# A change to a kernel

A Trainium2 kernel in Tile. Each change is traced through the code before it is run; then its result is given, and at the end why.

## The inputs

The reference program's inputs, by name, type and shape:

~~~text
x: float32 [4, 56, 56, 96]
L0_conv_norm_w: float32 [96]
L0_conv_norm_b: float32 [96]
L0_conv_in_w: float32 [384, 96]
L0_conv_out_w: float32 [96, 192]
L0_conv_ssm_dtw: float32 [4, 192, 12]
L0_conv_ssm_dtb: float32 [4, 192]
L0_conv_ssm_xw: float32 [4, 44, 192]
L0_conv_ssm_Alog: float32 [4, 192, 16]
L0_conv_ssm_D: float32 [4, 192]
L0_conv_dir_w: float32 [4]
L0_conv_norm2_w: float32 [96]
L0_conv_norm2_b: float32 [96]
L0_conv_ffn_w1: float32 [384, 96]
L0_conv_ffn_b1: float32 [384]
L0_conv_ffn_w2: float32 [96, 384]
L0_conv_ffn_b2: float32 [96]
L1_conv_dw_w: float32 [96, 1, 3, 3]
L1_conv_dw_b: float32 [96]
L1_conv_bn1_g: float32 [96]
L1_conv_bn1_b: float32 [96]
L1_conv_bn1_m: float32 [96]
L1_conv_bn1_v: float32 [96]
L1_conv_pw_w: float32 [96, 96]
L1_conv_pw_b: float32 [96]
L1_conv_bn2_g: float32 [96]
L1_conv_bn2_b: float32 [96]
L1_conv_bn2_m: float32 [96]
L1_conv_bn2_v: float32 [96]
L1_conv_ln_g: float32 [96]
L1_conv_ln_b: float32 [96]
L1_conv_in_proj_w: float32 [384, 96]
L1_conv_conv_w: float32 [192, 1, 3, 3]
L1_conv_conv_b: float32 [192]
L1_conv_x_proj_w: float32 [4, 38, 192]
L1_conv_dt_w: float32 [4, 192, 6]
L1_conv_dt_b: float32 [4, 192]
L1_conv_A_logs: float32 [768, 16]
L1_conv_Ds: float32 [768]
L1_conv_out_norm_g: float32 [192]
L1_conv_out_norm_b: float32 [192]
L1_conv_out_proj_w: float32 [96, 192]
L1_conv_fus_w: float32 [96, 192]
L1_conv_fus_b: float32 [96]
L1_conv_fus_ln_g: float32 [96]
L1_conv_fus_ln_b: float32 [96]
L2_attn_Wqkv: float32 [96, 288]
L2_attn_bqkv: float32 [288]
L2_attn_Wff: float32 [96, 96]
L2_attn_bff: float32 [96]
L2_ffn_W1: float32 [384, 96]
L2_ffn_b1: float32 [384]
L2_ffn_W2: float32 [96, 384]
L2_ffn_b2: float32 [96]
L3_attn_Wqkv: float32 [96, 288]
L3_attn_bqkv: float32 [288]
L3_attn_Wff: float32 [96, 96]
L3_attn_bff: float32 [96]
L3_ffn_W1: float32 [384, 96]
L3_ffn_b1: float32 [384]
L3_ffn_W2: float32 [96, 384]
L3_ffn_b2: float32 [96]
~~~

## The kernel

This version passes the check below. Parts that the changes do not touch are left out, as marked.

~~~python
from contextlib import ExitStack
from itertools import chain
import numpy as np
import concourse.bass as bass
import concourse.tile as tile
from concourse import mybir
from concourse._compat import with_exitstack
from concourse.masks import make_identity
F32 = mybir.dt.float32
F16 = mybir.dt.float16
BF16 = mybir.dt.bfloat16
F8 = mybir.dt.float8e5
# ... lines 13 to 16 left out
HS = 56
L = HS * HS
C = 96
DI = 192
NS = 16
NE = 2
NG = 3
NQ = 4
NT = 112
CW = 448
CR = CW // HS
NCW = L // CW
# ... lines 29 to 39 stand in the diff
    def __init__(self, rows):
        self.rows, self.parts, self.at, self.n = rows, [], {}, 0
    def add(self, name, a):
        a = np.asarray(a)
        a = a.reshape(a.shape[0], -1)
        if a.shape[0] < self.rows:
            a = np.concatenate([a, np.zeros((self.rows - a.shape[0], a.shape[1]), a.dtype)], 0)
        self.at[name] = (self.n, a.shape[1])
        self.parts.append(a)
        self.n += a.shape[1]
    def array(self):
        return np.ascontiguousarray(np.concatenate(self.parts, 1))
# ... lines 52 to 54 left out
def lay_out(i):
    i = {k: np.asarray(v) for k, v in i.items()}
    c96, c128, w96, w128, q96, q128 = Cols(C), Cols(128), Cols(C), Cols(128), Cols(C), Cols(128)
    p0, p1 = "L0_conv_", "L1_conv_"
    for n in ("norm_w", "norm_b", "norm2_w", "norm2_b", "ffn_b2"):
        c96.add("0" + n, i[p0 + n][:, None])
    for n in (
        "dw_b bn1_g bn1_b bn1_m bn1_v pw_b bn2_g bn2_b bn2_m bn2_v ln_g ln_b fus_b fus_ln_g fus_ln_b"
    ).split():
        c96.add("1" + n, i[p1 + n][:, None])
    c96.add("1dw_w", i[p1 + "dw_w"].reshape(C, 9))
    for l in "23":
        c96.add(l + "bq", i[f"L{l}_attn_bqkv"][:C, None])
        c96.add(l + "bff", i[f"L{l}_attn_bff"][:, None])
        c96.add(l + "b2", i[f"L{l}_ffn_b2"][:, None])
        c128.add(l + "b1", i[f"L{l}_ffn_b1"].reshape(3, 128).T)
# ... lines 71 to 80 left out
    wd = np.zeros((2, 4, 128, WD), np.float32)
    for l, (xw, dw, db, al, dd) in enumerate(scan):
        r = RANK[l]
        for k in range(4):
# ... lines 85 to 89 left out
            wt = np.zeros((128, C), np.float32)
            for e in range(NE):
                wt[64 * e + 32 : 64 * e + 32 + r] = dw[k].T[:, C * e : C * e + C]
            bias = np.zeros((128, NE), np.float32)
# ... lines 94 to 104 left out
    ):
        c128.add(n + "a", v[:128])
        c128.add(n + "b", v[128:])
    w96.add("0in", _in_blocks(i[p0 + "in_w"].T))
    w96.add("1in", _in_blocks(i[p1 + "in_proj_w"].T))
    w96.add("0w1", i[p0 + "ffn_w1"].T)
# ... lines 111 to 119 left out
    for l in "23":
        w96.add(l + "qkv", i[f"L{l}_attn_Wqkv"])
        w96.add(l + "ff", i[f"L{l}_attn_Wff"])
        q96.add(l + "w1", i[f"L{l}_ffn_W1"].T)
        q128.add(l + "w2", i[f"L{l}_ffn_W2"].T.reshape(3, 128, C).transpose(1, 0, 2))
    bqkv = np.stack([i[f"L{l}_attn_bqkv"] for l in "23"])
    cols = {"c96": c96, "c128": c128, "w96": w96, "w128": w128, "q96": q96, "q128": q128}
    arrays = {"x": np.ascontiguousarray(i["x"]).reshape(NB, L, C), "bqkv": bqkv, "wd": wd}
    arrays.update({k: v.array() for k, v in cols.items()})
    return arrays, {k: v.at for k, v in cols.items()}
class Net:
    def __init__(self, ctx, tc, aps, at, out):
        self.tc, self.nc, self.aps, self.at, self.out = tc, tc.nc, aps, at, out
        pool = lambda name, **kw: ctx.enter_context(tc.tile_pool(name=name, **kw))
        self.const = pool("const", bufs=1)
        self.big = pool("big", bufs=1)
        self.psum = pool("psum", bufs=1, space=bass.MemoryType.PSUM)
        self.dram = pool("dram", bufs=1, space=bass.MemoryType.DRAM)
        self.setup()
        self.dg = None
        self.U = [self.big.tile([C, L], F32, name=f"U{e}") for e in range(NE)]
        self.Y = [self.big.tile([C, L], F32, name=f"Y{e}") for e in range(NE)]
        self.sp = pool("scan", bufs=2)
        self.wp = pool("work", bufs=2)
        d = lambda name, *shape: [self.dram.tile(list(shape), F32, name=f"{name}{i}") for i in range(NB)]
# ... lines 145 to 151 stand in the diff
        a, n = self.at[group][name]
        return self.tiles[group][:, a : a + n]
    def fold(self, name, w, g=None):
        nc = self.nc
        n = w.shape[1]
        o = self.const.tile([C, n], F32, name=name)
        if g is not None:
            nc.vector.tensor_scalar_mul(o, w, g)
            w = o
        ps = self.ps()
        nc.tensor.matmul(ps[:C, :n], self.avg96, w, start=True, stop=True)
        nc.vector.tensor_tensor(o, w, ps[:C, :n], ALU.subtract)
        return o
    def fold_bias(self, name, w, b, extra=None):
        nc = self.nc
        o = self.const.tile([128, 3], F32, name=name)
        ps = self.ps()
        for m in range(3):
            nc.tensor.matmul(ps[:, m : m + 1], w[:, 128 * m : 128 * m + 128], b, start=True, stop=True)
        if extra is None:
# ... lines 172 to 175 left out
    def small(self, name, rows, cols, *terms):
        nc = self.nc
        o = self.const.tile([rows, cols], F32, name=name)
        ps = self.ps()
        for i, (a, b) in enumerate(terms):
            nc.tensor.matmul(ps[:rows, :cols], a, b, start=i == 0, stop=i == len(terms) - 1)
        nc.vector.tensor_copy(o, ps[:rows, :cols])
        return o
    def setup(self):
        nc, tc, const = self.nc, self.tc, self.const
        par = self.par
        self.tiles = {}
        for g in ("c96", "c128", "w128"):
            t = const.tile(list(self.aps[g].shape), F32, name=g)
            nc.scalar.dma_start(t, self.aps[g])
            self.tiles[g] = t
        self.qkv = const.tile([C + 1, 2, 3 * C], F32, name="qkv")
        for n in range(2):
            nc.scalar.dma_start(self.qkv[C : C + 1, n, :], self.aps["bqkv"][n : n + 1, :])
        self.ident = const.tile([128, 128], F32, name="ident")
# ... lines 196 to 204 left out
        self.avg96 = const.tile([C, C], F32, name="avg96")
        nc.vector.memset(self.avg96, 1.0 / C)
        self.cen96 = const.tile([C, C], F32, name="cen96")
        nc.vector.tensor_tensor(self.cen96, self.ident[:C, :C], self.avg96, ALU.subtract)
        self.avg192 = const.tile([128, 1], F32, name="avg192")
# ... lines 210 to 216 left out
        self.eps = {}
        for e in (1e-5, 1e-6):
            self.eps[e] = const.tile([128, 1], F32, name=f"eps{int(1e6 * e + 0.5)}")
# ... lines 220 to 239 left out
        self.cscale = const.tile([128, 4], F32, name="cscale")
        nc.vector.memset(self.cscale, 1.0)
        nc.vector.tensor_copy(self.cscale[:NS], w[:NS])
        self.skip = []
# ... lines 244 to 256 left out
        for n, bias in (("bn1", "1dw_b"), ("bn2", "1pw_b")):
# ... lines 258 to 261 left out
            nc.vector.tensor_tensor(s, s, par("c96", f"1{n}_g"), ALU.mult)
            nc.vector.tensor_tensor(t, par("c96", bias), par("c96", f"1{n}_m"), ALU.subtract)
            nc.vector.tensor_tensor(t, t, s, ALU.mult)
            nc.vector.tensor_tensor(t, t, par("c96", f"1{n}_b"), ALU.add)
            bn[n] = (s, t)
        self.bn1 = bn["bn1"]
        self.w1q = const.tile([C, 2, 3, 128], F8, name="w1q")
        self.w2q = const.tile([128, 2, 3, C], F8, name="w2q")
        self.b1q = const.tile([128, 2, 3], F32, name="b1q")
        self.b2q = const.tile([C, 2], F32, name="b2q")
        with tc.tile_pool(name="stage", bufs=1) as st:
# ... lines 273 to 278 left out
            for n, l in enumerate("23"):
                t = st.tile([128, 3], F8, name="b1s")
                nc.vector.tensor_copy(t, par("c128", l + "b1"), saturate=False)
                nc.vector.tensor_copy(self.b1q[:, n, :], t)
                t = st.tile([C, 1], F8, name="b2s")
                nc.vector.tensor_copy(t, par("c96", l + "b2"), saturate=False)
                nc.vector.tensor_copy(self.b2q[:, n : n + 1], t)
            t = st.tile(list(self.aps["w96"].shape), F32, name="w96")
            nc.scalar.dma_start(t, self.aps["w96"])
            self.tiles["w96"] = t
            c96 = lambda n: par("c96", n)
            self.in_w = [
                self.fold("in0", par("w96", "0in"), c96("0norm_w")),
                self.fold("in1", par("w96", "1in"), c96("1ln_g")),
            ]
            self.in_b = [
                self.fold_bias("inb0", par("w96", "0in"), c96("0norm_b")),
                self.fold_bias("inb1", par("w96", "1in"), c96("1ln_b")),
            ]
            self.w1 = self.fold("w1", par("w96", "0w1"), c96("0norm2_w"))
            self.b1 = self.fold_bias("b1", par("w96", "0w1"), c96("0norm2_b"), par("c128", "0b1"))
            self.wff = const.tile([C, 2, C], F32, name="wff")
            self.wqt = const.tile([C, 2, C], F32, name="wqt")
            for n, l in enumerate("23"):
                f = st.tile([C, 3 * C], F32, name="qkvf")
                w = par("w96", l + "qkv")
                ps = self.ps()
                nc.tensor.matmul(ps[:C, : 3 * C], self.avg96, w, start=True, stop=True)
                nc.vector.tensor_tensor(self.qkv[:C, n], w, ps[:C, : 3 * C], ALU.subtract)
                ps = self.ps()
                nc.tensor.transpose(ps[:C, :C], self.qkv[:C, n, :C], self.ident[:C, :C])
                nc.vector.tensor_copy(self.wqt[:, n], ps[:C, :C])
                nc.vector.tensor_copy(self.wff[:, n], par("w96", l + "ff"))
            s2, t2 = bn["bn2"]
            t = st.tile([C, C], F32, name="pws")
            nc.vector.tensor_scalar_mul(t, par("w96", "1pw"), s2)
            self.wc = self.small("wc", C, C, (t, par("w96", "1fa")))
            self.bf = self.small("bf", C, 1, (par("w96", "1fa"), t2))
            nc.vector.tensor_tensor(self.bf, self.bf, c96("1fus_b"), ALU.add)
            out = par("w96", "1out")
            self.wyg, self.wyb = [], []
            for n, s in (("a", slice(0, 128)), ("b", slice(128, DI))):
                rows = s.stop - s.start
                y = self.small("wy" + n, rows, C, (out[:, s], par("w96", "1fb")))
                for l, p in ((self.wyg, "1g"), (self.wyb, "1b")):
                    t = const.tile([rows, C], F32, name="w" + p + n)
                    nc.vector.tensor_scalar_mul(t, y, par("c128", p + n)[:rows])
                    l.append(t)
# ... lines 327 to 406 stand in the diff
        return ps
    def scans(self):
        nc, sp = self.nc, self.sp
        chunks = []
        for l in range(2):
            for i in range(NB):
                for n, (orient, rev) in enumerate(ORDER):
                    for step in range(NCS):
                        ch = Step()
                        ch.l, ch.i, ch.orient, ch.rev, ch.step = l, i, orient, rev, step
                        ch.k = 2 * orient + rev if l == 0 else orient + 2 * rev
                        ch.c = NCS - 1 - step if rev else step
# ... lines 419 to 440 stand in the diff
            b = self.spread_b(ch, q)
            v = sp.tile([128, NG, CS], F32, name="v", bufs=3)
            ahead = NQ * e + q not in OWN
            if ahead:
                nc.gpsimd.tensor_tensor(v[:, 2], ch.du[e][:, 2], ch.cb[q][:, 1], ALU.mult)
            return b, v, ahead
        nxt = begin(0)
        das = [decay(0, g) for g in range(NG)]
# ... lines 449 to 480 stand in the diff
                if g == 2 and ch.step < NCS - 1:
# ... lines 482 to 497 stand in the diff
            self.y = self.psum.tile([128, 512], F32, tag="y", name="y", bufs=1)[:, :CS]
        for n, g in enumerate((0, 1, 2, 2)):
            nc.tensor.matmul(
                self.y[32 * n : 32 * n + 32], self.four, hc[:, g], start=q == 0 or n == 3, stop=n == 3,
# ... lines 502 to 524 stand in the diff
        blocks = [slice(q * NT, (q + 1) * NT) for q in range(4)]
# ... lines 526 to 560 stand in the diff
        return t
    def diagonals(self, *weights):
        t = self.wp.tile([128, 9, 192], F32, name="dg", bufs=1)
        out, n = [], 0
        for w in weights:
            p = w.shape[0]
# ... lines 567 to 572 stand in the diff
    def conv(self, diag, win, lo, *parts):
        taps = [4, 0, 1, 2, 3, 5, 6, 7, 8]
        for n, tap in enumerate(taps):
            dy, dx = tap // 3 - 1, tap % 3 - 1
            x0, x1 = max(0, -dx), min(HS, HS - dx)
            for ps, r0, rows in parts:
                o = ps.rearrange("p (a b) -> p a b", b=HS)
                a, e = max(r0, -dy), min(r0 + rows, HS - dy)
                self.nc.tensor.matmul(
# ... lines 582 to 589 stand in the diff
        self.nc.sync.dma_start(
# ... lines 591 to 617 stand in the diff
        w2 = par("w128", "0w2").rearrange("p (m c) -> p m c", m=3)
        def part(c):
            s = slice(c * CW, (c + 1) * CW)
# ... lines 621 to 774 stand in the diff
                    return
# ... lines 776 to 809 stand in the diff
        else:
            nc.vector.tensor_tensor(self.g, self.g, ps, ALU.add)
    def attention(self, n):
        nc = self.nc
        m = C + 1
        def step(rows, *terms):
            ps = self.ps()[:rows, :C]
            nc.tensor.matmul(ps, *terms, start=True, stop=True)
# ... lines 818 to 872 stand in the diff
    shape, dtype = inputs["x"].shape, inputs["x"].dtype
    data, at = lay_out(inputs)
    nc = _bacc.Bacc("TRN2", target_bir_lowering=False, num_devices=1)
    arrays, aps = {}, {}
    for name, a in data.items():
        arrays[f"in_{name}_dram"] = a
        aps[name] = nc.dram_tensor(
            f"in_{name}_dram", a.shape, mybir.dt.from_np(a.dtype), kind="ExternalInput"
        ).ap()
    out = nc.dram_tensor("out_0_dram", (NB, L, C), mybir.dt.from_np(dtype), kind="ExternalOutput").ap()
    with tile.TileContext(nc) as tc:
        tile_net(tc, aps, at, out)
    r = _run(nc, [arrays], core_ids=[0])
    return r.results[0]["out_0_dram"].reshape(shape)
~~~

## The check

Each version is built for the chip and then run in the instruction-level simulator with its race detector on. The run must end, and the outputs must be finite and agree with the reference within bounds. A version can fail by a data race, a semaphore race, a deadlock, NaN or inf, wrong values, a read of memory that it has not written, or a refusal by the build. The simulator fills memory that was never written with NaN and refuses most reads of bytes that still belong to an earlier tile. Tile gives a tile its slot at its first write; tiles of one tag take their slots in the order in which the code first writes them, while other ready work may be reordered; a deadlock over slots is found when the kernel is built.

## Change 1, to the kernel above

~~~diff
--- before.py
+++ after.py
@@ -29,11 +29,13 @@
 CS = 448
 NCS = L // CS
 RANK = (12, 6)
-NW = 10
-NWIN = 2
-UNITS = 4 * NCS * NE * NG * NQ
-OWN = (5, 6)
-LAST = NE * NG * NQ
+NW = 13
+NWIN = 3
+OWN = (4, 5)
+FULL = 4 * NCS * NE * NQ - 13
+TURNS = (150, 150, 150, 150, 150, 220, 220, 220)
+BANKS = 2
+DEPTH = 3
 ORDER = ((0, 0), (0, 1), (1, 0), (1, 1))
 WD = NE * 128 + C + NE + NE * NQ * NG
 class Cols:
@@ -145,7 +147,7 @@
         self.xd, self.xrd = d("x", C, L), d("xr", C, L)
         self.ud, self.zd, self.yd, self.md = d("u", DI, L), d("z", DI, L), d("y", DI, L), d("m", DI, L)
     def ps(self):
-        return self.psum.tile([128, 512], F32, tag="ps", name="ps", bufs=3)
+        return self.psum.tile([128, 512], F32, tag="ps", name="ps", bufs=BANKS)
     def w(self, rows=128):
         return self.wp.tile([128, CW], F32, tag="w", name="w", bufs=NW)[:rows]
     def par(self, group, name):
@@ -327,80 +329,118 @@
     def in_order(self, a, orient, lo, n):
         a = a.rearrange("p (h w) -> p w h" if orient else "p (h w) -> p h w", w=HS)
         return a[:, lo // HS : (lo + n) // HS, :]
+    def pp(self):
+        return self.psum.tile([128, 512], F32, tag="pp", name="pp", bufs=1)[:, :CS]
     def project_step(self, ch):
+        ch.ps = self.pp()
+        for e in range(NE):
+            self.nc.tensor.matmul(
+                ch.ps.rearrange("p (a b) -> p a b", b=HS), ch.par.wx[:, e],
+                self.in_order(self.U[e], ch.orient, ch.c * CS, CS), start=e == 0, stop=e == NE - 1,
+            )
+    def parameters(self, ch):
         nc, sp = self.nc, self.sp
-        l, i, k = ch.l, ch.i, ch.k
         if ch.first:
             for n in range(4):
                 a = slice(n * L // 4, (n + 1) * L // 4)
                 for e in range(NE):
-                    nc.sync.dma_start(self.U[e][:, a], self.ud[i][C * e : C * e + C, a])
+                    nc.sync.dma_start(self.U[e][:, a], self.ud[ch.i][C * e : C * e + C, a])
         if ch.step == 0:
+            self.p = p = Step()
             wd = sp.tile([128, WD], F32, name="wd")
-            nc.sync.dma_start(wd, self.aps["wd"][l, k])
+            nc.sync.dma_start(wd, self.aps["wd"][ch.l, ch.k])
             a = NE * 128
-            self.wx = wd[:C, :a].rearrange("p (e m) -> p e m", e=NE)
-            self.wt = wd[:, a : a + C]
+            p.wx = wd[:C, :a].rearrange("p (e m) -> p e m", e=NE)
+            p.wt = wd[:, a : a + C]
             a += C
-            self.dtb = wd[:C, a : a + NE]
-            na = sp.tile([128, NE, NQ, NG], F32, name="na")
-            nc.scalar.activation(na.rearrange("p e q g -> p (e q g)"), wd[:, a + NE :], AF.Exp)
-            nc.gpsimd.tensor_scalar_mul(na, na, -1.0)
-            self.na = na
-            self.carry = sp.tile([128, NE, NQ, NG], F32, name="carry")
-        ch.na, ch.carry, ch.wt, ch.dtb = self.na, self.carry, self.wt, self.dtb
-        ps = self.ps()[:, :CS]
-        for e in range(NE):
-            nc.tensor.matmul(
-                ps.rearrange("p (a b) -> p a b", b=HS), self.wx[:, e],
-                self.in_order(self.U[e], ch.orient, ch.c * CS, CS), start=e == 0, stop=e == NE - 1,
-            )
+            p.dtb = wd[:C, a : a + NE]
+            p.alog = wd[:, a + NE :]
+            p.na = sp.tile([128, NE, NQ, NG], F32, name="na")
+            p.carry = sp.tile([128, NE, NQ, NG], F32, name="carry")
+        ch.par = self.p
+    def rows(self, ch):
+        nc, sp, p = self.nc, self.sp, ch.par
+        if ch.step == 0:
+            na = p.na.rearrange("p e q g -> p (e q g)")
+            nc.scalar.activation(na, p.alog, AF.Exp)
+            nc.vector.tensor_scalar_mul(na, na, -1.0)
         ch.cf = sp.tile([128, CS], F32, name="cf")
-        if l == 0:
-            nc.scalar.activation(ch.cf, ps, AF.Copy, scale=self.cscale[:, k : k + 1])
+        if ch.l == 0:
+            nc.scalar.activation(ch.cf, ch.ps, AF.Copy, scale=self.cscale[:, ch.k : ch.k + 1])
         else:
-            nc.scalar.copy(ch.cf, ps)
+            nc.scalar.copy(ch.cf, ch.ps)
+    def step_sizes(self, ch):
+        nc = self.nc
         ch.cd = self.dram.tile([2 * NS, CS], F32, tag="cd", name="cd", bufs=3)
         nc.sync.dma_start(ch.cd, ch.cf[: 2 * NS])
-    def step_sizes(self, ch):
-        nc, sp = self.nc, self.sp
-        r = RANK[ch.l]
-        ch.dtc, ch.dd = [], []
-        ps = [self.ps()[:C, :CS] for e in range(NE)]
+        self.step_size(ch, 0)
+    def step_size(self, ch, e):
+        rows = slice(64 * e + 32, 64 * e + 32 + RANK[ch.l])
+        ch.ps = self.pp()[:C]
+        self.nc.tensor.matmul(ch.ps, ch.par.wt[rows], ch.cf[rows], start=True, stop=True)
+    def softplus(self, ch):
         for e in range(NE):
-            rows = slice(64 * e + 32, 64 * e + 32 + r)
-            nc.tensor.matmul(ps[e], ch.wt[rows], ch.cf[rows], start=True, stop=True)
-        for e in range(NE):
-            dt = sp.tile([C, CS], F32, name="dtc")
-            nc.scalar.activation(dt, ps[e], AF.Softplus, bias=ch.dtb[:, e : e + 1])
-            d = self.dram.tile([2, C, CS], F32, tag="dd", name="dd", bufs=4)
-            nc.sync.dma_start(d[0], dt)
+            if e:
+                self.step_size(ch, e)
+            dt = self.sp.tile([C, CS], F32, name="dtc")
+            self.nc.scalar.activation(dt, ch.ps, AF.Softplus, bias=ch.par.dtb[:, e : e + 1])
             ch.dtc.append(dt)
-            ch.dd.append(d)
     def times_u(self, ch, e):
-        nc = self.nc
         du = self.sp.tile([C, CS], F32, name="duc")
-        nc.gpsimd.tensor_tensor(
+        self.nc.gpsimd.tensor_tensor(
             du.rearrange("p (a b) -> p a b", b=HS),
             ch.dtc[e].rearrange("p (a b) -> p a b", b=HS),
             self.in_order(self.U[e], ch.orient, ch.c * CS, CS),
             ALU.mult,
         )
-        nc.sync.dma_start(ch.dd[e][1], du)
-    def spread(self, ch, e):
-        for n, l in ((0, ch.dt), (1, ch.du)):
-            t = self.sp.tile([128, NG, CS], F32, name="dt" if n == 0 else "du")
-            for s in range(4):
-                self.nc.sync.dma_start(
-                    t[32 * s : 32 * s + 32], ch.dd[e][n].rearrange("(g d) t -> d g t", d=32)
-                )
-            l.append(t)
+        ch.duc.append(du)
+    def park(self, l, t):
+        d = self.dram.tile([C, CS], F32, tag="dd", name="dd", bufs=8)
+        self.nc.sync.dma_start(d, t)
+        l.append(d)
+    def spread(self, l, d, name):
+        t = self.sp.tile([128, NG, CS], F32, name=name)
+        for s in range(4):
+            self.nc.sync.dma_start(t[32 * s : 32 * s + 32], d.rearrange("(g d) t -> d g t", d=32))
+        l.append(t)
     def fetch(self, ch, q):
         t = self.sp.tile([128, 2, CS], F32, name="cb", bufs=6)
         rows = ch.cd.rearrange("(k n) t -> n k t", k=2)
         for s in range(4):
             self.nc.sync.dma_start(t[32 * s : 32 * s + 32], rows[q + 4 * s].partition_broadcast(32))
         ch.cb.append(t)
+    def prepare(self, ch, follow, r):
+        if r == 0:
+            self.spread(ch.du, ch.dud[1], "du")
+            self.spread(ch.dt, ch.dtd[1], "dt")
+            self.fetch(ch, 3)
+        if follow is None:
+            return
+        if r == 0:
+            self.rows(follow)
+        elif r == 1:
+            self.step_sizes(follow)
+        elif r == 2:
+            self.softplus(follow)
+        elif r == 3:
+            self.times_u(follow, 0)
+            for e in range(NE):
+                self.park(follow.dtd, follow.dtc[e])
+        elif r == 4:
+            self.times_u(follow, 1)
+            self.park(follow.dud, follow.duc[0])
+            self.spread(follow.dt, follow.dtd[0], "dt")
+        elif r == 5:
+            self.park(follow.dud, follow.duc[1])
+            self.spread(follow.du, follow.dud[0], "du")
+        if r > 4:
+            self.fetch(follow, r - 5)
+    def prepare_ahead(self, far, r):
+        if far is not None:
+            if r == 5:
+                self.parameters(far)
+            elif r == 7:
+                self.project_step(far)
     def spread_b(self, ch, q):
         ps = self.psum.tile([128, 512], F32, tag="b", name="b", bufs=1)[:, :CS]
         self.nc.tensor.matmul(ps, self.sel[:, q], ch.cf, start=True, stop=True)
@@ -419,22 +459,23 @@
                         ch.first = n == 0 and step == 0
                         ch.skip = n == 0
                         ch.last = n == 3 and step == NCS - 1
-                        ch.dt, ch.du, ch.cb = [], [], []
+                        for n_ in ("dt", "du", "cb", "dtc", "duc", "dtd", "dud"):
+                            setattr(ch, n_, [])
                         chunks.append(ch)
-        ch = chunks[0]
-        self.project_step(ch)
-        self.step_sizes(ch)
-        self.times_u(ch, 0)
-        self.spread(ch, 0)
-        self.times_u(ch, 1)
-        for q in range(3):
-            self.fetch(ch, q)
+        first, second = chunks[:2]
+        self.parameters(first)
+        self.project_step(first)
+        for r in range(8):
+            self.prepare(Step(), first, r) if r else self.rows(first)
+        self.parameters(second)
+        self.project_step(second)
         rounds = [(ch, e, q) for ch in chunks for e in range(NE) for q in range(NQ)]
         nexts = dict(zip(chunks, chunks[1:]))
+        afters = dict(zip(chunks, chunks[2:]))
         def decay(n, g):
             ch, e, q = rounds[n]
             da = self.psum.tile([128, 512], F32, tag="da", name="da", bufs=3)[:, :CS]
-            nc.scalar.activation(da, ch.dt[e][:, g], AF.Exp, scale=ch.na[:, e, q, g : g + 1])
+            nc.scalar.activation(da, ch.dt[e][:, g], AF.Exp, scale=ch.par.na[:, e, q, g : g + 1])
             return da
         def begin(n):
             ch, e, q = rounds[n]
@@ -449,32 +490,24 @@
         late = None
         for n, (ch, e, q) in enumerate(rounds):
             r = NQ * e + q
-            follow = nexts.get(ch)
-            if r == 0:
-                self.spread(ch, 1)
-                self.fetch(ch, 3)
-            if follow is not None:
-                if r == 3:
-                    self.project_step(follow)
-                elif r == 4:
-                    self.step_sizes(follow)
-                    self.times_u(follow, 0)
-                elif r == 5:
-                    self.spread(follow, 0)
-                    self.times_u(follow, 1)
-                if r > 4:
-                    self.fetch(follow, r - 5)
             way = slice(None, None, -1) if ch.rev else slice(None)
             end = 0 if ch.rev else CS - 1
             b, v, ahead = nxt
-            at = ch.carry[:, e, q]
+            at = ch.par.carry[:, e, q]
             for g in range(2 if ahead else 3):
                 nc.vector.tensor_tensor(v[:, g], ch.du[e][:, g], b, ALU.mult)
             more = n + 1 < len(rounds)
             if more:
                 nxt = begin(n + 1)
+            self.prepare(ch, nexts.get(ch), r)
+            yield "C", n, r
+            self.prepare_ahead(afters.get(ch), r)
+            if late is not None and late[2] == 0 and n > 1:
+                self.keep_sums(*rounds[n - 2])
             for g in range(NG):
                 da, das[g] = das[g], None
+                if g == 2:
+                    yield "F", n, r
                 nc.vector.tensor_tensor_scan(
                     v[:, g, way], da[:, way], v[:, g, way], at[:, g : g + 1] if ch.step else 0.0, ALU.mult, ALU.add
                 )
@@ -482,16 +515,14 @@
                     nc.scalar.copy(at.unsqueeze(2), v[:, :, end : end + 1])
                 if more:
                     das[g] = decay(n + 1, g)
-                if g < 2:
-                    yield ch
             hc = sp.tile([128, NG, CS], F32, name="hc")
             nc.gpsimd.tensor_tensor(hc, v, ch.cb[q][:, 0].unsqueeze(1).to_broadcast([128, NG, CS]), ALU.mult)
             if late is not None:
                 self.add_up(*late)
             late = (ch, e, q, hc)
-            yield ch
         self.add_up(*late)
-        yield None
+        self.keep_sums(ch, e, q)
+        yield "C", len(rounds), 0
     def add_up(self, ch, e, q, hc):
         nc = self.nc
         if q == 0:
@@ -502,23 +533,22 @@
             )
         if q < NQ - 1:
             return
+        o = self.y[:C].rearrange("p (a b) -> p a b", b=HS)
+        a, w = (self.U[e], self.skip[ch.l][:, e]) if ch.skip else (self.Y[e], self.ident[:C, :C])
+        nc.tensor.matmul(o, w, self.in_order(a, ch.orient, ch.c * CS, CS), start=False, stop=True)
+    def keep_sums(self, ch, e, q):
         y = self.in_order(self.Y[e], ch.orient, ch.c * CS, CS)
-        o = self.y[:C].rearrange("p (a b) -> p a b", b=HS)
-        if ch.skip:
-            u = self.in_order(self.U[e], ch.orient, ch.c * CS, CS)
-            nc.tensor.matmul(o, self.skip[ch.l][:, e], u, start=False, stop=True)
-        else:
-            nc.tensor.matmul(o, self.ident[:C, :C], y, start=False, stop=True)
-        nc.scalar.copy(y, o)
+        self.nc.scalar.copy(y, self.y[:C].rearrange("p (a b) -> p a b", b=HS))
         if ch.last:
-            nc.sync.dma_start(self.yd[ch.i][C * e : C * e + C], self.Y[e])
+            self.nc.sync.dma_start(self.yd[ch.i][C * e : C * e + C], self.Y[e])
     def factor(self, x):
-        nc = self.nc
-        xc = self.ps()
-        nc.tensor.matmul(xc[:C, :CW], self.cen96, x, start=True, stop=True)
-        sq = self.w(C)
-        nc.scalar.activation(sq, xc[:C, :CW], AF.Square)
-        return sq, xc[:C, :CW]
+        xc = self.ps()[:C, :CW]
+        self.nc.tensor.matmul(xc, self.cen96, x, start=True, stop=True)
+        return xc
+    def squares(self, xc):
+        sq = self.w(xc.shape[0])
+        self.nc.scalar.activation(sq, xc, AF.Square)
+        return sq
     def spread_factor(self, eps, *terms):
         nc = self.nc
         ps = self.ps()
@@ -526,35 +556,51 @@
         for q, b in enumerate(blocks):
             for n, (sq, avg) in enumerate(terms):
                 nc.tensor.matmul(ps[:NT, q : q + 1], sq[:, b], avg, start=n == 0, stop=n == len(terms) - 1)
-        rs = self.wp.tile([NT, 4], F32, name="rs", bufs=2)
+        yield "F0"
+        rs = self.wp.tile([NT, 4], F32, name="rs", bufs=6)
         nc.scalar.activation(rs, ps[:NT, :4], AF.Identity, bias=self.eps[eps][:NT])
         nc.gpsimd.tensor_tensor(rs, rs, self.power[:NT], ALU.pow)
+        yield "C1"
         ps = self.ps()[:C, :CW]
         for q, b in enumerate(blocks):
             nc.tensor.matmul(
                 ps[:, b], rs[:, q : q + 1].to_broadcast([NT, C]), self.ident[:NT, :NT], start=True, stop=True
             )
         return ps
+    def normed(self, eps, x, held, out=None):
+        xc = self.factor(x)
+        yield "F0"
+        sq = self.squares(xc)
+        yield "C1"
+        f = yield from self.spread_factor(eps, (sq, self.avg96[:, :1]))
+        yield f"C{held}"
+        out = self.w(C) if out is None else out
+        self.nc.vector.tensor_tensor(out, x, f, ALU.mult)
+        return out
     def project(self, l, i, xr, s):
         nc = self.nc
         b = self.in_b[l]
         d = (self.ud, self.md)[l][i]
-        tiles = []
-        for m in range(3):
-            ps = self.ps()[:, :CW]
-            nc.tensor.matmul(ps, self.in_w[l][:, 128 * m : 128 * m + 128], xr, start=True, stop=True)
-            t = self.w()
-            if m == 0:
-                nc.scalar.activation(t, ps, AF.Identity, bias=b[:, 0:1])
-                nc.sync.dma_start(d[:128, s], t)
-            elif m == 1:
-                nc.scalar.activation(t, ps, AF.Silu, bias=b[:, 1:2])
-                nc.sync.dma_start(self.zd[i][:128, s], t)
-            else:
-                nc.scalar.activation(t[64:], ps[64:], AF.Silu, bias=b[64:, 2:3])
-                nc.sync.dma_start(self.zd[i][128:, s], t[64:])
-                nc.scalar.activation(t[:64], ps[:64], AF.Identity, bias=b[:64, 2:3])
-                nc.sync.dma_start(d[128:, s], t[:64])
+        yield "C2"
+        ps = []
+        for m in (1, 2):
+            ps.append(self.ps()[:, :CW])
+            nc.tensor.matmul(ps[-1], self.in_w[l][:, 128 * m : 128 * m + 128], xr, start=True, stop=True)
+        yield "C1"
+        t = [self.w(), self.w()]
+        nc.scalar.activation(t[0], ps[0], AF.Silu, bias=b[:, 1:2])
+        nc.scalar.activation(t[1][64:], ps[1][64:], AF.Silu, bias=b[64:, 2:3])
+        nc.scalar.activation(t[1][:64], ps[1][:64], AF.Identity, bias=b[:64, 2:3])
+        p = self.ps()[:, :CW]
+        nc.tensor.matmul(p, self.in_w[l][:, :128], xr, start=True, stop=True)
+        yield "F0"
+        nc.sync.dma_start(self.zd[i][:128, s], t[0])
+        nc.sync.dma_start(self.zd[i][128:, s], t[1][64:])
+        nc.sync.dma_start(d[128:, s], t[1][:64])
+        t = self.w()
+        nc.scalar.activation(t, p, AF.Identity, bias=b[:, 0:1])
+        yield "C0"
+        nc.sync.dma_start(d[:128, s], t)
     def get(self, d, rows, s):
         t = self.w(rows)
         self.nc.sync.dma_start(t, d[:, s])
@@ -567,6 +613,7 @@
             d = t[:p, :, n : n + p]
             for tap in range(9):
                 self.nc.gpsimd.tensor_scalar_mul(d[:, tap], self.ident[:p, :p], w[:, tap : tap + 1])
+                yield "F0"
             out.append(d)
             n += p
         return out
@@ -582,8 +629,8 @@
                     o[:, a - r0 : e - r0, x0:x1], diag[:, tap], win[:, a + dy - lo : e + dy - lo, x0 + dx : x1 + dx],
                     start=n == 0, stop=n == 8,
                 )
-            if n % 3 == 2:
-                yield
+            if n % 2 and n < 8:
+                yield "C1"
     def window(self, d, rows, c):
         lo, hi = max(0, CR * c - 1), min(HS, CR * c + CR + 1)
         t = self.wp.tile([128, CR + 2, HS], F32, name="win", bufs=NWIN)[:rows]
@@ -591,27 +638,38 @@
             t[:, : hi - lo].rearrange("p a b -> p (a b)"), d[:, lo * HS : hi * HS]
         )
         return t, lo
+    def overlap(self, part, n, depth):
+        live, c = [], 0
+        while live or c < n:
+            if self.slot == "C" and c < n and len(live) < depth:
+                live.append([part(c), "C0", 0])
+                c += 1
+            for g in list(live):
+                new = int(g[1][1:])
+                if g[1][0] == self.slot and sum(h[2] for h in live) - g[2] + new <= BANKS:
+                    g[1], g[2] = next(g[0], None), new
+                    if g[1] is None:
+                        live.remove(g)
+            yield
     def load(self, i):
         nc = self.nc
         def part(c):
             s = slice(c * CW, (c + 1) * CW)
             t = self.w(NT)[:, : 4 * C].rearrange("q (t c) -> q t c", t=4)
             nc.sync.dma_start(t, self.aps["x"][i, s].rearrange("(t q) c -> q t c", q=NT))
+            yield "C0"
+            yield "C1"
             ps = self.ps()[:C, :CW]
             for q in range(4):
                 nc.tensor.transpose(ps[:, q * NT : (q + 1) * NT], t[:, q, :], self.ident[:NT, :NT])
+            yield "F0"
             x = self.w(C)
             nc.scalar.copy(x, ps)
+            yield "C1"
             nc.sync.dma_start(self.xd[i][:, s], x)
-            yield
-            sq, _ = self.factor(x)
-            yield
-            f = self.spread_factor(1e-6, (sq, self.avg96[:, :1]))
-            xr = self.w(C)
-            nc.vector.tensor_tensor(xr, x, f, ALU.mult)
-            yield
-            self.project(0, i, xr, s)
-        yield from overlap(part, NCW)
+            xr = yield from self.normed(1e-6, x, 0)
+            yield from self.project(0, i, xr, s)
+        yield from self.overlap(part, NCW, DEPTH)
     def middle(self, i):
         nc = self.nc
         par = self.par
@@ -621,154 +679,191 @@
             d, z = self.yd[i], self.zd[i]
             ya, yb, za, zb = self.get(d[:128], 128, s), self.get(d[128:], 64, s), self.get(z[:128], 128, s), self.get(z[128:], 64, s)
             x = self.get(self.xd[i], C, s)
+            yield "C0"
+            yield "C1"
             nc.vector.tensor_tensor(ya, ya, za, ALU.mult)
             nc.vector.tensor_tensor(yb, yb, zb, ALU.mult)
-            yield
             ps = self.ps()[:C, :CW]
             nc.tensor.matmul(ps, par("w128", "0outa"), ya, start=True, stop=False)
             nc.tensor.matmul(ps, par("w128", "0outb")[:64], yb, start=False, stop=True)
+            yield "C1"
             nc.vector.tensor_tensor(x, x, ps, ALU.add)
-            yield
-            sq, _ = self.factor(x)
-            yield
-            f = self.spread_factor(1e-6, (sq, self.avg96[:, :1]))
-            xr = self.w(C)
-            nc.vector.tensor_tensor(xr, x, f, ALU.mult)
-            yield
-            g = []
-            for m in range(3):
-                ps = self.ps()[:, :CW]
-                nc.tensor.matmul(ps, self.w1[:, m * 128 : (m + 1) * 128], xr, start=True, stop=True)
+            xr = yield from self.normed(1e-6, x, 1)
+            g, ps = [], [self.ps()[:, :CW]]
+            nc.tensor.matmul(ps[0], self.w1[:, :128], xr, start=True, stop=True)
+            yield "C0"
+            g.append(self.w())
+            nc.scalar.activation(g[0], ps[0], AF.Gelu, bias=self.b1[:, :1])
+            yield "C2"
+            for m in (1, 2):
+                ps.append(self.ps()[:, :CW])
+                nc.tensor.matmul(ps[m], self.w1[:, m * 128 : (m + 1) * 128], xr, start=True, stop=True)
+            yield "C0"
+            for m in (1, 2):
                 g.append(self.w())
-                nc.scalar.activation(g[m], ps, AF.Gelu, bias=self.b1[:, m : m + 1])
-            yield
+                nc.scalar.activation(g[m], ps[m], AF.Gelu, bias=self.b1[:, m : m + 1])
+            yield "C1"
             ps = self.ps()[:C, :CW]
             for m in range(3):
                 nc.tensor.matmul(ps, w2[:, m, :], g[m], start=m == 0, stop=m == 2)
+            yield "C1"
             nc.vector.scalar_tensor_tensor(x, ps, par("c96", "0ffn_b2"), x, ALU.add, ALU.add)
             nc.sync.dma_start(self.xd[i][:, s], x)
-            yield
-            sq, _ = self.factor(x)
-            yield
-            f = self.spread_factor(1e-5, (sq, self.avg96[:, :1]))
-            xr = self.w(C)
-            nc.vector.tensor_tensor(xr, x, f, ALU.mult)
-            yield
-            self.project(1, i, xr, s)
-        yield from overlap(part, NCW)
+            xr = yield from self.normed(1e-5, x, 0)
+            yield from self.project(1, i, xr, s)
+        yield from self.overlap(part, NCW, DEPTH)
         if self.dg is None:
-            self.dg = self.diagonals(par("c128", "1conv_wa"), par("c128", "1conv_wb")[:64])
+            yield from self.run(self.diagonals(par("c128", "1conv_wa"), par("c128", "1conv_wb")[:64]))
+            self.dg = self.got
         dga, dgb = self.dg
         def convolve(c):
             s = slice(c * CW, (c + 1) * CW)
             wa, lo = self.window(self.md[i][:128], 128, c)
             wb, _ = self.window(self.md[i][128:], 64, c)
+            yield "C0"
+            yield "C1"
             ps = self.ps()[:, :CW]
             yield from self.conv(dga, wa, lo, (ps, c * CR, CR))
+            yield "C1"
             t = self.w()
             nc.scalar.activation(t, ps, AF.Silu, bias=par("c128", "1conv_ba"))
-            nc.sync.dma_start(self.ud[i][:128, s], t)
             ps = self.ps()
-            t = self.w(64)
             o = [ps[64 * h : 64 * h + 64, : CW // 2] for h in range(2)]
             yield from self.conv(dgb, wb, lo, *[(o[h], c * CR + h * CR // 2, CR // 2) for h in range(2)])
+            nc.sync.dma_start(self.ud[i][:128, s], t)
+            yield "C0"
+            t = self.w(64)
             for h in range(2):
                 nc.scalar.activation(
                     t[:, h * CW // 2 : (h + 1) * CW // 2], o[h], AF.Silu, bias=par("c128", "1conv_bb")[:64]
                 )
+            yield "C0"
             nc.sync.dma_start(self.ud[i][128:, s], t)
-        yield from overlap(convolve, NCW, 1)
+        yield from self.overlap(convolve, NCW, 2)
+    def run(self, part):
+        def whole(_):
+            yield "C1"
+            self.got = yield from part
+        yield from self.overlap(whole, 1, 1)
     def tail(self, i):
         nc = self.nc
         par = self.par
         if len(self.dg) > 1:
-            self.dg = self.diagonals(par("c96", "1dw_w"))
+            yield from self.run(self.diagonals(par("c96", "1dw_w")))
+            self.dg = self.got
         (dgx,) = self.dg
         def part(c):
             s = slice(c * CW, (c + 1) * CW)
             d, z = self.yd[i], self.zd[i]
-            ya, yb, za, zb = self.get(d[:128], 128, s), self.get(d[128:], 64, s), self.get(z[:128], 128, s), self.get(z[128:], 64, s)
-            pa, pb = self.ps()[:, :CW], self.ps()[:64, :CW]
+            za, zb = self.get(z[:128], 128, s), self.get(z[128:], 64, s)
+            win, lo = self.window(self.xd[i], C, c)
+            yield "C0"
+            yield "C1"
+            ps = self.ps()[:C, :CW]
+            yield from self.conv(dgx, win, lo, (ps, c * CR, CR))
+            ya, yb = self.get(d[:128], 128, s), self.get(d[128:], 64, s)
+            yield "F0"
+            fo = self.w(C)
+            nc.scalar.activation(fo, ps, AF.Relu, bias=self.bn1[1], scale=self.bn1[0])
+            yield "C1"
+            ps = self.ps()[:C, :CW]
+            nc.tensor.matmul(ps, self.wc, fo, start=True, stop=False)
+            nc.tensor.matmul(ps, self.wyb[0], za, start=False, stop=False)
+            nc.tensor.matmul(ps, self.wyb[1], zb, start=False, stop=True)
+            yield "F0"
+            nc.scalar.activation(fo, ps, AF.Identity, bias=self.bf)
+            yield "C1"
+            pa = self.ps()[:, :CW]
             nc.tensor.matmul(pa, self.cen192, ya, start=True, stop=False)
             nc.tensor.matmul(pa, self.neg192[:64], yb, start=False, stop=True)
+            yield "F1"
+            sa = self.squares(pa)
+            yield "C1"
+            nc.vector.tensor_tensor(za, za, pa, ALU.mult)
+            pb = self.ps()[:64, :CW]
             nc.tensor.matmul(pb, self.neg192[:, :64], ya, start=True, stop=False)
             nc.tensor.matmul(pb, self.cen192[:64, :64], yb, start=False, stop=True)
-            nc.scalar.activation(ya, pa, AF.Square)
+            yield "F1"
             nc.scalar.activation(yb, pb, AF.Square)
-            aa, ab = self.w(), self.w(64)
-            nc.vector.tensor_tensor(aa, za, pa, ALU.mult)
-            nc.vector.tensor_tensor(ab, zb, pb, ALU.mult)
-            yield
-            f = self.spread_factor(1e-5, (ya, self.avg192), (yb, self.avg192[:64]))
+            yield "C1"
+            nc.vector.tensor_tensor(zb, zb, pb, ALU.mult)
+            f = yield from self.spread_factor(1e-5, (sa, self.avg192), (yb, self.avg192[:64]))
+            yield "F0"
             rs = self.w(C)
             nc.scalar.copy(rs, f)
+            yield "C1"
             ps = self.ps()[:C, :CW]
-            nc.tensor.matmul(ps, self.wyg[0], aa, start=True, stop=False)
-            nc.tensor.matmul(ps, self.wyg[1], ab, start=False, stop=True)
-            fo = self.w(C)
-            nc.vector.tensor_tensor(fo, rs, ps, ALU.mult)
-            yield
-            win, lo = self.window(self.xd[i], C, c)
-            ps = self.ps()[:C, :CW]
-            yield from self.conv(dgx, win, lo, (ps, c * CR, CR))
-            co = self.w(C)
-            nc.scalar.activation(co, ps, AF.Relu, bias=self.bn1[1], scale=self.bn1[0])
-            ps = self.ps()[:C, :CW]
-            nc.tensor.matmul(ps, self.wc, co, start=True, stop=False)
-            nc.tensor.matmul(ps, self.wyb[0], za, start=False, stop=False)
-            nc.tensor.matmul(ps, self.wyb[1], zb, start=False, stop=True)
-            nc.vector.scalar_tensor_tensor(fo, ps, self.bf, fo, ALU.add, ALU.add)
-            yield
-            sq, xc = self.factor(fo)
+            nc.tensor.matmul(ps, self.wyg[0], za, start=True, stop=False)
+            nc.tensor.matmul(ps, self.wyg[1], zb, start=False, stop=True)
+            yield "C1"
+            nc.vector.tensor_tensor(rs, rs, ps, ALU.mult)
+            nc.vector.tensor_tensor(fo, fo, rs, ALU.add)
+            xc = self.factor(fo)
+            yield "F0"
+            sq = self.squares(xc)
             nc.scalar.activation(fo, xc, AF.Copy, scale=par("c96", "1fus_ln_g"))
-            yield
-            f = self.spread_factor(1e-5, (sq, self.avg96[:, :1]))
+            yield "C1"
+            f = yield from self.spread_factor(1e-5, (sq, self.avg96[:, :1]))
+            yield "C1"
             nc.vector.tensor_tensor(fo, fo, f, ALU.mult)
             x = self.w(C)
             r = c * CR - lo
             nc.vector.scalar_tensor_tensor(
                 x, fo, par("c96", "1fus_ln_b"), win[:, r : r + CR].rearrange("p a b -> p (a b)"), ALU.add, ALU.add
             )
-            yield
             nc.sync.dma_start(self.md[i][:C, s], x)
             yield from self.gram(0, i, c, x, s)
-        yield from overlap(part, NCW)
+        yield from self.overlap(part, NCW, DEPTH)
         for n in range(2):
-            wq, bq = self.attention(n)
-            yield
+            yield from self.run(self.attention(n))
+            wq, bq = self.got
             def ffn(c):
                 s = slice(c * CW, (c + 1) * CW)
                 d = self.md[i][:C]
                 x, xr = self.get(d, C, s), self.get(self.xrd[i], C, s)
+                yield "C0"
+                yield "C1"
                 ps = self.ps()[:C, :CW]
                 nc.tensor.matmul(ps, wq, xr, start=True, stop=True)
+                yield "C1"
                 nc.vector.scalar_tensor_tensor(x, ps, bq, x, ALU.add, ALU.add)
-                yield
-                sq, xc = self.factor(x)
+                xc = self.factor(x)
+                yield "F0"
+                sq = self.squares(xc)
                 xs = self.w(C)
                 nc.scalar.copy(xs, xc)
-                yield
-                f = self.spread_factor(1e-5, (sq, self.avg96[:, :1]))
-                xq = self.wp.tile([C, CW], F8, name="xq", bufs=1)
+                yield "C1"
+                f = yield from self.spread_factor(1e-5, (sq, self.avg96[:, :1]))
+                yield "C1"
+                xq = self.wp.tile([C, CW], F8, name="xq", bufs=DEPTH)
                 nc.vector.tensor_tensor(xq, xs, f, ALU.mult, saturate=False)
-                yield
-                hq = self.wp.tile([128, 3, CW], F8, name="hq", bufs=1)
+                h = self.wp.tile([128, 3, CW], F16, name="h", bufs=2)
+                ps = self.ps()[:, :CW]
+                nc.tensor.matmul(ps, self.w1q[:, n, 0, :], xq, start=True, stop=True)
+                yield "F0"
+                nc.scalar.copy(h[:, 0], ps)
+                yield "C2"
+                ps = []
+                for m in (1, 2):
+                    ps.append(self.ps()[:, :CW])
+                    nc.tensor.matmul(ps[-1], self.w1q[:, n, m, :], xq, start=True, stop=True)
+                yield "F0"
+                for m in (1, 2):
+                    nc.scalar.copy(h[:, m], ps[m - 1])
+                yield "C1"
+                hq = self.wp.tile([128, 3, CW], F8, name="hq", bufs=2)
                 for m in range(3):
-                    ps = self.ps()[:, :CW]
-                    nc.tensor.matmul(ps, self.w1q[:, n, m, :], xq, start=True, stop=True)
-                    h = self.wp.tile([128, CW], F16, name="h", bufs=1)
-                    nc.scalar.copy(h, ps)
-                    nc.vector.tensor_scalar(h, h, self.b1q[:, n, m : m + 1], 0.0, ALU.add, ALU.max)
-                    nc.vector.tensor_copy(hq[:, m], h, saturate=False)
-                yield
+                    nc.vector.tensor_scalar(h[:, m], h[:, m], self.b1q[:, n, m : m + 1], 0.0, ALU.add, ALU.max)
+                nc.vector.tensor_copy(hq, h, saturate=False)
                 ps = self.ps()[:C, :CW]
                 for m in range(3):
                     nc.tensor.matmul(ps, self.w2q[:, n, m, :], hq[:, m], start=m == 0, stop=m == 2)
-                y = self.wp.tile([128, CW], F16, name="h", bufs=1)[:C]
+                yield "F0"
+                y = self.wp.tile([C, CW], F16, name="yq", bufs=2)
                 nc.scalar.copy(y, ps)
+                yield "C1"
                 nc.vector.tensor_scalar(y, y, self.b2q[:, n : n + 1], None, ALU.add)
                 nc.vector.tensor_tensor(x, x, y, ALU.add)
-                yield
                 if n == 0:
                     nc.sync.dma_start(d[:, s], x)
                     yield from self.gram(1, i, c, x, s)
@@ -776,34 +871,34 @@
                 ps = self.ps()
                 for q in range(4):
                     nc.tensor.transpose(ps[:NT, q * C : (q + 1) * C], x[:, q * NT : (q + 1) * NT], self.ident[:C, :C])
+                yield "F0"
                 o = self.w()
                 nc.scalar.copy(o[:NT, : 4 * C], ps[:NT, : 4 * C])
+                yield "C0"
                 nc.sync.dma_start(
                     self.out[i, s].rearrange("(t q) c -> q t c", q=NT),
                     o[:NT, : 4 * C].rearrange("q (t c) -> q t c", t=4),
                 )
-            yield from overlap(ffn, NCW)
+            yield from self.overlap(ffn, NCW, DEPTH)
     def gram(self, n, i, c, x, s):
         nc = self.nc
-        sq, _ = self.factor(x)
-        yield
-        f = self.spread_factor(1e-5, (sq, self.avg96[:, :1]))
-        xr = self.wp.tile([C + 1, CW], F32, name="xra", bufs=1)
-        nc.gpsimd.memset(xr[C : C + 1], 1.0)
-        nc.vector.tensor_tensor(xr[:C], x, f, ALU.mult)
+        xr = self.wp.tile([C + 1, CW], F32, name="xra", bufs=DEPTH)
+        nc.vector.memset(xr[C : C + 1], 1.0)
+        yield from self.normed(1e-5, x, 1, xr[:C])
         nc.sync.dma_start(self.xrd[i][:, s], xr[:C])
-        yield
         m = C + 1
         ps = self.ps()
         for q in range(4):
             nc.tensor.transpose(ps[:NT, q * m : (q + 1) * m], xr[:, q * NT : (q + 1) * NT], self.ident[:m, :m])
+        yield "F0"
         t = self.w()
         nc.scalar.copy(t[:NT, : 4 * m], ps[:NT, : 4 * m])
-        yield
+        yield "C1"
         ps = self.ps()[:m, :m]
         for q in range(4):
             a = t[:NT, q * m : (q + 1) * m]
             nc.tensor.matmul(ps, a, a, start=q == 0, stop=q == 3)
+        yield "C0"
         if c == 0:
             self.g = self.wp.tile([m, m], F32, name="gram", bufs=2)
             nc.vector.tensor_copy(self.g, ps)
@@ -818,55 +913,64 @@
             o = self.wp.tile([m, C], F32, tag="at", name="at", bufs=2)[:rows]
             return ps, o
         ps, gv = step(m, self.g, self.qkv[:, n, 2 * C :])
+        yield "C1"
         nc.vector.tensor_copy(gv, ps)
         ps, kv = step(C, gv, self.qkv[:, n, C : 2 * C])
+        yield "C1"
         nc.vector.tensor_tensor(kv, ps, self.mask.rearrange("p a b -> p (a b)"), ALU.mult)
         ps, p = step(C, kv, self.wff[:, n])
+        yield "C1"
         nc.vector.tensor_copy(p, ps)
         l = "23"[n]
         ps = self.ps()[:C, :1]
         nc.tensor.matmul(ps, p, self.par("c96", l + "bq"), start=True, stop=True)
+        yield "C1"
         bq = self.wp.tile([C, 1], F32, name="bq", bufs=2)
         nc.vector.tensor_tensor(bq, ps, self.par("c96", l + "bff"), ALU.add)
         ps, _ = step(C, self.wqt[:, n], p)
+        yield "C0"
         wq = self.wp.tile([C, C], F32, name="wq", bufs=2)
         nc.vector.tensor_copy(wq, ps)
         return wq, bq
 class Step:
     pass
-def overlap(part, n, depth=2):
-    live, done, c = [], object(), 0
-    while live or c < n:
-        if c < n and len(live) < depth:
-            live.append(part(c))
-            c += 1
-        for g in list(live):
-            if next(g, done) is done:
-                live.remove(g)
-            yield
 @with_exitstack
 def tile_net(ctx: ExitStack, tc: tile.TileContext, aps, at, out):
     net = Net(ctx, tc, aps, at, out)
-    for _ in net.load(0):
-        pass
+    def alone(stage):
+        net.slot = "C"
+        for _ in stage:
+            net.slot = "CF"[net.slot == "C"]
+    alone(net.load(0))
     beside = [
         [net.load(1), net.load(2), net.load(3)], [net.middle(0)], [net.middle(1)], [net.middle(2)], [net.middle(3)],
         [net.tail(0)], [net.tail(1)], [net.tail(2)],
     ]
-    lengths = [120] + 4 * [125] + 3 * [275]
-    rest = iter(())
-    for n, ch in enumerate(net.scans()):
-        p, u = divmod(n, UNITS)
-        if u == 1 and p < len(beside):
-            rest, taken = chain(*beside[p]), 0
-        if u >= 1:
-            due = lengths[min(p, 7)] * u // (UNITS - LAST)
-            if u >= UNITS - LAST:
-                due = 10**6
-            while taken < due and next(rest, rest) is not rest:
+    rounds = 4 * NCS * NE * NQ
+    E = mybir.EngineType
+    with tc.manual_schedule(engines={E.PE, E.Activation, E.DVE, E.Pool}):
+        rest = iter(())
+        for slot, n, r in net.scans():
+            p, u = divmod(n, rounds)
+            net.slot = slot
+            if slot == "C" and u == 1 and p < 8:
+                rest, taken = chain(*beside[p]), 0
+            if u < 1 or p == 8:
+                continue
+            if slot == "F":
+                next(rest, None)
+            elif (r != 2 or p > 4) and taken * FULL <= TURNS[p] * u:
                 taken += 1
-    for _ in net.tail(3):
-        pass
+                next(rest, None)
+            if u == FULL and slot == "F":
+                left = 0
+                while True:
+                    net.slot = "CF"[net.slot == "C"]
+                    if next(rest, rest) is rest:
+                        break
+                    left += 1
+                print("phase", p, "turns", taken, "left", left)
+    alone(net.tail(3))
 def kernel(**inputs):
     import concourse.bacc as _bacc
     from concourse.bass_utils import run_bass_kernel_spmd as _run
~~~

### Trace

1. The hunks in order.
   - Constants: NW 13, NWIN 3, FULL, TURNS, BANKS 2, DEPTH 3; UNITS and LAST go.
   - `ps` gets `bufs=BANKS`; a new PSUM tag `pp` has one bank.
   - `project_step` is split into `parameters`, `project_step` and `rows`. `park`, `prepare` and `prepare_ahead` are new; the step-size code and `spread` are rewritten. Tag `dd` becomes [C, CS] with `bufs=8`.
   - `scans`: two chunks of look-ahead, yields "C" and "F", and `keep_sums` separated from `add_up`.
   - `factor` and `squares` are now separate; `spread_factor`, `normed` and `project` now yield labels with a bank count.
   - `diagonals`, `conv`, `overlap`, `load`, `middle`, `tail`, `gram` and `attention` follow the labels; `h`, `hq`, `xq` and `xra` change slots.
   - The driver runs under `tc.manual_schedule` for four engines, with a new start and end of each phase.

2. PSUM space. `ps` 2, `pp` 1, `b` 1, `da` 3 and `y` 1 make 8 banks of 2 KiB, which is the whole of PSUM per the Trainium skill (PSUM page). A [128, 512] F32 tile is exactly one bank. This fits.

3. Do the labels keep `ps` within two live tiles? In `overlap`, a segment runs only when `sum(h[2] for h in live) - g[2] + new <= BANKS`. In `project`, "C2" takes two, so the others hold zero. The "C1" segment reads both with three ACT instructions and then writes `p`, whose slot comes from an earlier reader. In `middle`, `normed(1e-6, x, 1)` multiplies by `f` and then writes `ps[0]`: the release of `f` stands before it in code. In `tail`, `pa` is read by `squares` in "F1" and by the multiply in "C1", before `pb` is written. `conv` holds one bank through all its yields. The bank counts hold.

4. Is `U` overwritten too soon? A phase has 28 chunks of 8 rounds, 224 rounds. The next image's first chunk gets `parameters(far)` in chunk 26 at r = 5, round 213. The last readers of the old `U` are `project_step` for chunk 27 (chunk 25, r = 7) and `times_u(follow, 1)` for chunk 27 (chunk 26, r = 4). Skip matmuls occur only for n == 0 orientations. All stand earlier in code, so the DMA is a tracked write after reads.

5. Is `ud` of the next image complete by round 213? FULL = 4·7·2·4 − 13 = 211. At `u == FULL and slot == "F"` the `while True` exhausts `rest`. So load(1) finishes its `ud[1]` DMAs by round 211, at least two rounds before they are read. That end of the phase closes.

6. Parameters and look-ahead order. `ch.par` is set in `parameters` two chunks ahead. `project_step` reads `ch.par.wx` at r = 7 of the chunk two before; `rows` reads `ch.ps` at r = 0 of the chunk one before. `pp` is written next by `step_size(ch, 0)` at r = 1, after that read. `softplus` at r = 2 reads it, then e = 1 rewrites it, then reads again. At r = 7 the next project follows. One bank suffices.
   For the first chunk, `self.rows(first)` stands for r = 0, then r = 1 to 7 run with `follow` = first. `fetch` runs for q 0, 1, 2; q = 3, `dud[1]` and `dtd[1]` are spread at r = 0 of its own rounds, after being parked at r = 5 and r = 3. These have writers.

7. Does `keep_sums` come before the accumulator bank is taken again? At the end of round n, `add_up(*late)` handles round n−1. Round 3 (q = 3) is added at the end of round 4. At n = 5, `late[2] == 0`, so `keep_sums(*rounds[3])` runs. The next `add_up` with q == 0, for round 4, comes at the end of round 5. The copy stands before the new `y` tile, and `self.y` still names the old one. This part is sound.

8. Where does the last `keep_sums` of an image fall against the consumer of `yd`? For image 0 the last chunk covers rounds 216 to 223. With e = 0, round 219 has q = 3 and is kept in round 221: `yd[0][0:96]` is issued there. With e = 1, round 223 is added at the end of round 224 and kept when n = 225. In the body of round 225 the order is:
   - `self.prepare(...)`
   - `yield "C", n, r`
   - `self.prepare_ahead(...)`
   - `if late is not None and late[2] == 0 and n > 1: self.keep_sums(*rounds[n - 2])`

   So the yield for n = 225 stands before the DMA `self.nc.sync.dma_start(self.yd[ch.i][C * e : C * e + C], self.Y[e])` for rows 96 to 191.

9. What does the driver do on that yield? `divmod(225, 224)` gives p = 1, u = 1, with r = 1. `if slot == "C" and u == 1 and p < 8` sets `rest` to `chain(net.middle(0))` and `taken` to 0. Then `(r != 2 or p > 4) and taken * FULL <= TURNS[p] * u` is 0 ≤ 150, true, and `next(rest, None)` is called at once, with `net.slot` = "C".
   `middle(0)` reaches `self.overlap(part, NCW, DEPTH)` with no yield before it. There `live.append([part(c), "C0", 0])` is followed by the loop over `live`: the label letter equals the slot and 0 ≤ 2, so `next(g[0], None)` runs. The first segment of `part` is the line with `self.get(d[:128], 128, s), self.get(d[128:], 64, s)`, where `d = self.yd[i]`, all before its first `yield "C0"`.

10. Can a dependency repair this? `d[:128]` holds rows 0 to 127, of which 96 to 127 belong to e = 1, and `d[128:]` holds rows 128 to 191, all e = 1. No earlier line writes these rows of `yd[0]`: each image has its own `y` DRAM tile, and the only store is in `keep_sums` under `ch.last`. Tile derives a read-after-write edge from a write already in the code. Here the write follows the read, so the edge it makes holds the store back until after the load. The order is therefore the wrong one on every schedule: part 0 loads rows 96 to 191, columns 0 to 447, from DRAM that nothing has filled.
    Parts 1 and 2 start on later turns, after `keep_sums` has stood in the code; only part 0 is hit. The same pattern repeats for `middle(1)` at n = 449 and onward. The simulator's fill is NaN, which `ya * za` would carry into `x`.

11. The remaining places. The `w` tag under DEPTH 3: the starting part holds 5, another at most 4 (`x`, `g0..g2`), so 5 + 4 + 4 = 13 equals NW. Two starting parts together with one holding 4 would exceed it; whether the turns ever reach that is not settled here. `nc.vector.memset(xr[C : C + 1], 1.0)` starts at partition 96 and is SBUF only. GpSimd operands (`na` gone to VectorE, `duc`, `hc`) all lie in SBUF, which the Trainium skill (PSUM page) requires, since that engine cannot reach PSUM.

12. Weighing. The slot question in step 11 is only possible; the early load of `yd[0]` in steps 8 to 10 is certain and comes early in phase 1. It is ordered by Tile, so it is no race. The forecast is a failure by reading DRAM bytes never written, with NaN as the symptom if the read itself is let through.

Verdict before the run: it reads memory that it has not written, or goes out of bounds (chance of passing: 4 in 100).

### Result

The version produced NaN or inf.

~~~text
NonfiniteError: y0_278 has 14336 nan elements, 25%
~~~

## Trying a fix

Steps 8 to 10 found this fault. `y0_278` is likely the DRAM tile `y0`: image 0's `yd`. Of the 128 x 448 elements that `self.get(d[:128], 128, s)` reads, rows 96 to 127 are unwritten: 32 x 448 = 14336, the 25% named. `keep_sums` must precede the "C" yield.

~~~diff
--- before.py
+++ after.py
@@ -501,8 +501,8 @@
                 nxt = begin(n + 1)
             self.prepare(ch, nexts.get(ch), r)
+            if late is not None and late[2] == 0 and n > 1:
+                self.keep_sums(*rounds[n - 2])
             yield "C", n, r
             self.prepare_ahead(afters.get(ch), r)
-            if late is not None and late[2] == 0 and n > 1:
-                self.keep_sums(*rounds[n - 2])
             for g in range(NG):
                 da, das[g] = das[g], None
~~~

In round 225 the store of rows 96 to 191 now stands before `middle(0)` starts, so its loads wait for that write; later phases start alike. The copy still follows `add_up` of round 223 and precedes the next `y` tile. Slot counts and turns stay the same, and its producers stand earlier in each engine's order, so a new deadlock is unlikely. The main risk is a later fault in `middle` or `tail` that the NaN hid. Chance of passing: 83 in 100.

The patched version passed the check.

The pass confirms that the early load was this version's only fault in the check; on a chip the patched version was not run. The patch cures it: the store now precedes the turn. No overlap or part of the change is dropped, though every copy in the round loop, for e = 0 and e = 1 and in every chunk, also moves ahead of its round's "C" turn. Phases 5 to 7 needed no mending, since `tail` loads `yd` only after `conv`.

## Why change 1 failed

The rule comes from the code and from Tile: a dependency follows program order, so a store written later cannot feed this load. The old kernel stored inside `add_up`, before the yield with u = 2. Its `due` stayed 0 until u = 6 in phases 1 to 4 and until u = 3 in phases 5 to 7. A chip would be harmed as well (not run): it would load whatever DRAM held.

The trace in hindsight. Step 12 put first a failure by "reading DRAM bytes never written". It was that read, but the simulator reported it as NaN, the symptom that step 12 gave second, so the verdict named the wrong kind of failure. Steps 8 to 10 decided it, and their numbers recount: rounds 223, 224 and 225, u = 1, and 0 <= 150.

Step 11 is false for `tail`: "another at most 4" misses `za`, `zb`, `ya`, `yb`, `fo` and `sa`, six live `w` tiles before `pb` is formed. Its 13 was counted for `middle` and is no bound for `tail`. The patched version keeps the `w` lines and the turns, so its pass settles that slot doubt for the build and the simulator.

To carry over. When a change delays a store to a later point in a generator and the consumer is driven from a yield, count the round of the last store against the consumer's first turn: a load written ahead of the store gets no dependency on it.
